# A change to a kernel

A Trainium2 kernel in raw Bass. Each change is traced through the code before it is run; then its result is given, and at the end why.

## The inputs

From the reference program:

~~~python
kernel_name = 'mk_perceiver_d1_seqx_r4_5c6122'
~~~

The reference program's inputs, by name, type and shape:

~~~text
x: float32 [8, 64, 256]
ctx_1024: float32 [8, 1601, 256]
L0_xattn_Wq: float32 [256, 256]
L0_xattn_bq: float32 [256]
L0_xattn_Wk: float32 [256, 256]
L0_xattn_bk: float32 [256]
L0_xattn_Wv: float32 [256, 256]
L0_xattn_bv: float32 [256]
L0_xattn_Wo: float32 [256, 256]
L0_xattn_bo: float32 [256]
L0_attn_key: float32 [4, 512, 256]
L0_attn_value: float32 [4, 512, 256]
L0_attn_in_proj_weight: float32 [768, 256]
L0_attn_out_proj_weight: float32 [256, 256]
L0_ffn_Wg: float32 [256, 8]
L0_ffn_bg: float32 [8]
L0_ffn_W1: float32 [8, 256, 1024]
L0_ffn_b1: float32 [8, 1024]
L0_ffn_W2: float32 [8, 1024, 256]
L0_ffn_b2: float32 [8, 256]
~~~

## The kernel

This version passes the check below. Parts that the changes do not touch are left out, as marked.

~~~python
from contextlib import ExitStack
import concourse.bass as bass
from concourse import mybir
F32 = mybir.dt.float32
F32R = mybir.dt.float32r
BF16 = mybir.dt.bfloat16
ACT = mybir.ActivationFunctionType
ALU = mybir.AluOpType
AX = mybir.AxisListType
P = 128
B, Q, D = 8, 64, 256
S = 1601
H, DK = 16, 16
DC = D // P
HG = P // DK
G = H // HG
PAIRS = HG // 2
TOK = B * Q
TT = TOK // P
KT = -(-S // P)
ROWS = [min(P, S - P * k) for k in range(KT)]
CW = 402
CH = [0, 400, 800, S - CW]
NC = len(CH)
EDGE = [0] + [c + CW for c in CH]
ROW_TILES = 2
RT = P // ROW_TILES
RH = HG // ROW_TILES
E, HID = 8, 1024
HC = HID // P
EPS = 1e-5
SCALE = 0.25
FAR = -1e30
STEPS = 2 * KT
CONST_DMAS, LATE_DMAS = 2, 6
CONSTS_MADE = 4
RING = 5
TILE_LINKS = 23
K_UNITS = G * NC
PIECES = 4
PIECE = DC * HID // PIECES
K_AT = {k: [k] for k in range(K_UNITS)}
V_AT = {2: [0, 1]} | {k: [k - 1] for k in range(3, KT)}
def in_order(counts):
    return {k: range(sum(n for j, n in counts.items() if j < k), sum(n for j, n in counts.items() if j <= k))
            for k in counts}
M_PAIRS = K_UNITS * PAIRS // ROW_TILES
M_AT = in_order({1: 2, 2: 1, 3: 2, 4: 1, 5: 2, 6: 2, 7: 1, 8: 2, 9: 2, 10: 1})
SPLIT_AT = {2: (1, 3), 6: (2, 0), 8: (2, 1), 10: (2, 2)}
FIRST_K = {0: [0, 1], 1: [2, 3], 2: [4, 5], 3: [6, 7]}
FIRST_V = {1: [0], 2: [1], 3: [2, 3], 4: [4, 5], 5: [6, 7], 6: [8, 9], 7: [10], 8: [11]}
FIRST_M = in_order({1: 2, 2: 2, 3: 3, 4: 3, 5: 2, 6: 2, 7: 2})
FIRST_SPLIT = {0: [(0, 0), (0, 1)], 1: [(0, 2)], 2: [(0, 3)], 5: [(1, 0)], 7: [(1, 1)], 8: [(1, 2)]}
FIRST_STEPS = 10
SHIFT_AT = KT - 1
LAST_V_AT = 1
CHAIN_AT = {3: ["y1"], 5: ["xt1"], 6: ["qk", "v"], 8: ["s0"], 10: ["st00", "st01"], 12: ["s1"], 13: ["st10", "st11"],
            15: ["o0"], 16: ["o1"], 19: ["y2"], 21: ["xt2"], 22: ["router"], 24: ["gt"], 25: ["b2"]}
CHAIN_AT_LAST = {2: ["y1"], 4: ["xt1"], 5: ["qk", "v"], 7: ["s0"], 8: ["st00", "st01"], 10: ["s1"],
                 11: ["st10", "st11"], 12: ["o0", "o1"], 14: ["y2"], 16: ["xt2"], 17: ["router"], 19: ["gt"],
                 20: ["b2"]}
CHAIN_ALONE = {0: ["y1"], 2: ["xt1"], 3: ["qk", "v"], 5: ["s0", "s1"], 6: ["st00", "st01"], 7: ["st10", "st11"],
               8: ["o0"], 9: ["o1"], 11: ["y2"], 13: ["xt2"], 14: ["router"], 16: ["gt"], 17: ["b2"]}
SPLIT_W_AT = [5, 6, 7, 8, 9, 10, 11, 12]
FIRST_EXPERT_AT = [1, 2, 4, 7, 8, 10, 11, 12]
HALF = TT // 2
AFTER_WEIGHING = {"V", "VL"}
def both_tiles(pairs):
    return [("M", ROW_TILES * u + r) for u in pairs for r in range(ROW_TILES)]
READ_BY_ACT = {"v", "V", "VL", "X", "xt1", "qk", "st00", "st01", "st10", "st11", "xt2", "router", "gt"}
class Units:
    def __init__(self, before, batch_after, chain, own=True, after_shift=len(V_AT[SHIFT_AT])):
        chain = chain or {}
        self.chain = chain
        self.after_shift = after_shift
        self.before = before
        self.at = {}
        self.ahead = {}
        order = []
        for s in range(STEPS):
            bi, k = divmod(s, KT)
            self.ahead[s], row = step_units(k, own, batch_after > bi, chain.get(s, []))
            self.at[s] = []
            for kind, u in row:
                self.at[s].append((len(order), kind, u))
                order.append(kind)
        self.by_act = [k in READ_BY_ACT for k in order]
    def counts(self, n):
        a = sum(self.by_act[:n])
        return n, a, n - a
    def total(self):
        return self.counts(len(self.by_act))
    def wait_filled(self, eng, sem, n):
        eng.wait_ge(sem, self.before[0] + n + 1)
    def wait_read_act(self, eng, by_act, kind):
        n = next(n for s in range(STEPS) for n, k, _ in self.at[s] if k == kind)
        eng.wait_ge(by_act, self.before[1] + self.counts(n + 1)[1])
    def wait_shift(self, eng, by_act, bi):
        if bi == 0:
            eng.wait_ge(by_act, self.before[1] - self.after_shift)
        else:
            n = max(n for s in range(KT) for n, kind, _ in self.at[s] if kind == "X")
            eng.wait_ge(by_act, self.before[1] + self.counts(n + 1)[1])
    def wait_keys(self, eng, by_dve, bi):
        if bi == 0:
            eng.wait_ge(by_dve, self.before[2])
        else:
            n = max(n for s in range(KT) for n, kind, _ in self.at[s] if kind == "K")
            eng.wait_ge(by_dve, self.before[2] + self.counts(n + 1)[2])
    def wait_free(self, eng, by_act, by_dve, n):
        if n < RING:
            if n == 0 and not (isinstance(self.before[1], int) and self.before[1] == 0):
                eng.wait_ge(by_act, self.before[1])
                eng.wait_ge(by_dve, self.before[2])
            return
        a, d = self.counts(n - RING + 1)[1:]
        if self.by_act[n - RING]:
            eng.wait_ge(by_act, self.before[1] + a)
        else:
            eng.wait_ge(by_dve, self.before[2] + d)
def alternate(a, b):
    row = []
    while a or b:
        row += a[:1] + b[:1]
        a, b = a[1:], b[1:]
    return row
def step_units(k, own, following, chain):
    m = both_tiles(M_AT.get(k, [])) if following else []
    if following and k == SHIFT_AT:
        m = [("X", g) for g in range(G)]
    others = [("K", u) for u in K_AT.get(k, [])] if following else []
    others += [(c, 0) for c in chain]
    row = m + others
    ahead = len(m[:ROW_TILES])
    row += [("VL", KT - 1)] if own and k == LAST_V_AT else []
    row += [("V", u) for u in V_AT.get(k, [])] if following else []
    return ahead, row
def unit_of_max(u):
    c, rest = divmod(u, G * PAIRS)
    g, rest = divmod(rest, PAIRS)
    i, r = divmod(rest, ROW_TILES)
    width = EDGE[c + 1] - EDGE[c]
    return c, g, r * (PAIRS // ROW_TILES) + i, width + width % 2
def add(a, b, times=1):
    return tuple(x + times * y for x, y in zip(a, b))
def runs():
    prologue = Units((0, 0, 0), 0, None, False)
    order = []
    for s in range(FIRST_STEPS):
        others = [("K", u) for u in FIRST_K.get(s, [])] + [("V", u) for u in FIRST_V.get(s, [])]
        row = alternate([[o] for o in others], [both_tiles([u]) for u in FIRST_M.get(s, [])])
        row = [u for part in row for u in part]
        if s == FIRST_STEPS - 1:
            row = [("X", g) for g in range(G)]
        prologue.at[s] = [(len(order) + i, *r) for i, r in enumerate(row)]
        order += [kind for kind, _ in row]
    prologue.by_act = [k in READ_BY_ACT for k in order]
    first = Units(prologue.total(), 2, None, after_shift=0)
    start = add(first.before, first.total())
    middle_total = Units(start, 2, CHAIN_AT).total()
    def middle(t):
        return Units(add(start, middle_total, t - 1), 2, CHAIN_AT)
    last = Units(add(start, middle_total, TT - 2), 1, CHAIN_AT_LAST)
    tail = Units(add(last.before, last.total()), 0, CHAIN_ALONE, False)
    return prologue, first, middle, last, tail
PROLOGUE, FIRST, MIDDLE, LAST, TAIL = runs()
def perceiver_kernel(nc, x, ctx_t, w_t, wg_t, biases, bo_row, bg_row, w1, b1, w2, b2, eye, masks, causal, out):
    stack = ExitStack()
    with stack:
        def sem(name):
            return stack.enter_context(nc.semaphore(name))
        def sb(name, shape, dt=F32, where=stack):
            return where.enter_context(nc.sbuf_tensor(name, shape, dt))
        ident = sb("ident", [P, P])
        ones_bf = sb("ones_bf", [P, P], BF16)
        ident_bf = sb("ident_bf", [P, P], BF16)
        ones_f = sb("ones_f", [P, P])
        zero = sb("zero", [P, 1])
        neg_half = sb("neg_half", [P, TT])
        unused = sb("unused", [P, 1])
# ... lines 181 to 208 left out
        masked = sb("masked", [P, G * PAIRS, Q])
        own = masked[:, 0:2 * G, :]
        odd = masked[:, 2 * G:4 * G, :]
        neg_max2 = sb("neg_max2", [P, G * PAIRS])
# ... lines 213 to 225 left out
        with attn:
# ... lines 227 to 232 left out
            ctx_hi = sb("ctx_hi", [P, DC, S], F32R, attn)
# ... lines 234 to 236 left out
            for i in range(2):
                k_hi.append(sb(f"k_hi{i}", [P, G, S], F32R, attn))
                k_lo.append(sb(f"k_lo{i}", [P, G, S], F32R, attn))
            v_sb = sb("v_sb", [P, KT * D], F32, attn)
            probs = sb("probs", [P, 2, G * 512], F32, attn)
            prob_sum = sb("prob_sum", [P, G * 512], F32, attn)
# ... lines 243 to 264 left out
        bank = stack.enter_context(nc.psum_tensor("bank", [P, 8, 512], F32))
        UNIT, O = ROW_TILES, 7
# ... lines 267 to 285 left out
        ctx_hi_done = sem("ctx_hi_done")
        ctx_lo_done = sem("ctx_lo_done")
# ... lines 288 to 319 left out
        def chunk_of_all(e, c):
            return (e + 1) * HC + c
        def is_first(b):
            return isinstance(b, int) and b == 0
        def sum_probabilities(engine, eng, b, k, s):
            n = b * KT + k
            eng.wait_ge(exp_done, n + 1)
            if k == 0:
                if not is_first(b):
                    eng.wait_ge(denom_done, b)
                acc = zero[:, 0:1].broadcast_to([P, G * 512])
            else:
                eng.wait_ge(summed, n)
                acc = prob_sum[0:ROWS[k], :]
            engine.tensor_tensor(prob_sum[0:ROWS[k], :], probs[0:ROWS[k], s % 2, :], acc[0:ROWS[k]],
                                 ALU.add).then_inc(summed, 1)
        @block.sync
        def _(sp):
            sp.dma_start(x_all[:, :, :], x).then_inc(x_in, 16)
            def load(b, c):
                if not (is_first(b) and c < 2):
                    sp.wait_ge(ctx_lo_done, b * NC + c - 1)
                sp.dma_start(ctx_raw[:, c % 2, :, 0:EDGE[c + 1] - EDGE[c]],
                             ctx_t[b, :, :, EDGE[c]:EDGE[c + 1]]).then_inc(ctx_in[c % 2], 16)
            def load_expert(e, i):
                sp.dma_start(raw_sb[i][:, 0], w1[e]).then_inc(w_in[i], 16)
                sp.dma_start(raw_sb[i][:, 1], w2[e]).then_inc(w_in[i], 16)
# ... lines 347 to 358 left out
            with sp.Fori(1, TT) as t:
                for bi in range(2):
                    for c in range(NC):
                        load(2 * t + bi, c)
            sp.wait_ge(scores_done, (B - 1) * KT + LAST_V_AT + 2)
            load_expert(0, 0)
            sp.wait_ge(denom_done, B)
# ... lines 366 to 374 left out
        def _(pool):
# ... lines 376 to 383 left out
            def inverse_root(n, width=1):
                pool.wait_ge(stats_ready, n)
                nc.gpsimd.tensor_tensor(rstd[:, 0:width], var_eps[:, 0:width], neg_half[:, 0:width],
                                        ALU.pow).then_inc(rstd_ready, 1)
# ... lines 388 to 390 left out
            def tile(t, more, chain):
                for s in range(STEPS):
                    bi, k = divmod(s, KT)
                    b = 2 * t + bi
                    if not more == bi == 1:
                        sum_probabilities(nc.gpsimd, pool, b, k, s)
                    if "y1" in chain.get(s, []):
                        inverse_root(2 * t)
                    if "y2" in chain.get(s, []):
                        inverse_root(2 * t + 1)
# ... lines 401 to 407 left out
        def _(act):
            def split_hi(b, c):
                act.wait_ge(ctx_in[c % 2], 16 * (2 * b + c // 2 + 1))
                nc.scalar.activation(ctx_hi[:, :, EDGE[c]:EDGE[c + 1]], ctx_raw[:, c % 2, :, 0:EDGE[c + 1] - EDGE[c]],
                                     ACT.Copy).then_inc(ctx_hi_done, 1)
            def unit(units, n, kind, u, t, b, parity):
                if kind == "M" or kind in ("y1", "s0", "s1", "o0", "o1", "y2", "b2"):
                    return
                src = bank[:, UNIT + n % RING, :]
                units.wait_filled(act, filled, n)
                if kind == "K":
                    c, g = divmod(u, G)
                    nc.scalar.activation(k_hi[parity][:, g, EDGE[c]:EDGE[c + 1]], src[:, EDGE[c] - CH[c]:CW],
                                         ACT.Identity, bias=bias_sb[:, 1, g:g + 1]).then_inc(k_hi_done, 1)
                elif kind in ("V", "VL"):
                    nc.scalar.activation(v_sb[0:ROWS[u], u * D:u * D + D], src[0:ROWS[u], 0:D],
                                         ACT.Copy).then_inc(read_act, 1)
                elif kind == "X":
                    nc.scalar.activation(shift_rows[:, parity, u, :], src, ACT.Copy,
                                         scale=1.0 / RT).then_inc(read_act, 1)
                elif kind == "xt1":
                    nc.scalar.activation(xn_t[:, :, :].rearrange("p c n -> p (c n)"), src[:, 0:D],
                                         ACT.Copy).then_inc(read_act, 1)
                elif kind == "qk":
                    nc.scalar.activation(k2_t[:, :, :], src[:, G * P:2 * G * P].rearrange("p (g n) -> p g n", g=G),
                                         ACT.Copy)
                    nc.scalar.activation(q2_t[:, :, :], src[:, 0:G * P].rearrange("p (g n) -> p g n", g=G),
                                         ACT.Copy, scale=SCALE).then_inc(read_act, 1)
                elif kind == "v":
                    nc.scalar.activation(v2[:, :], src[:, 0:D], ACT.Copy).then_inc(read_act, 1)
                elif kind.startswith("st"):
                    bi, g = int(kind[2]), int(kind[3])
                    rows = slice(bi * Q, bi * Q + Q)
                    nc.scalar.activation(probs2[rows, g * 512:g * 512 + 512], src[rows, :], ACT.Exp)\
                        .then_inc(read_act, 1)
                elif kind == "xt2":
                    nc.scalar.activation(xn_t[:, :, :].rearrange("p c n -> p (c n)"), src[:, 0:D],
                                         ACT.Copy).then_inc(read_act, 1)
                    act.wait_ge(read_act, units.before[1] + units.counts(n + 1)[1])
                    nc.scalar.activation(xn2_hi[:, :, bass.ds(t * P, P)], xn_t[:, :, :], ACT.Copy)\
                        .then_inc(xn2_hi_done, 1)
                elif kind == "router":
                    act.wait_ge(negmax_ready, t + 1)
                    nc.scalar.activation(logits[:, :], src[:, 0:E], ACT.Exp, bias=row_max[:, :],
                                         accum_out=row_sum[:, :]).then_inc(read_act, 1)
                elif kind == "gt":
                    nc.scalar.activation(gates_t[:, :], src[0:E, 0:P], ACT.Copy).then_inc(read_act, 1)
            def step(units, s, t, b, parity):
                for late in (False, True):
                    for n, kind, u in units.at[s]:
                        if (kind in AFTER_WEIGHING) == late and not (kind == "X" and units is not PROLOGUE):
                            unit(units, n, kind, u, t, b, parity)
            def prepare(k):
                for b, c in FIRST_SPLIT.get(k, []) if k else []:
                    split_hi(b, c)
                step(PROLOGUE, k, 0, 0, 0)
            for b, c in FIRST_SPLIT[0]:
                split_hi(b, c)
            act.wait_ge(consts_in, CONST_DMAS * 16)
            act.wait_ge(consts_made, CONSTS_MADE)
            act.wait_ge(xt_psum, 1)
            nc.scalar.activation(xn_all_t[:, :, :], bank[:, 0:DC, :], ACT.Copy).then_inc(xt_ready, 1)
            prepare(0)
            act.wait_ge(q_psum, 1)
            for g in range(G):
                nc.scalar.activation(q_hi[:, :, g, :], bank[:, g, :].rearrange("p (b q) -> p b q", b=B),
                                     ACT.Identity, bias=bias_sb[:, 0, g:g + 1]).then_inc(q_hi_done, 1)
            for k in range(1, FIRST_STEPS):
                prepare(k)
            def split_w(i, count, j):
                w, part = divmod(j, PIECES)
                if j == 0:
                    act.wait_ge(w_in[i], count)
                at = slice(part * PIECE, part * PIECE + PIECE)
                nc.scalar.activation(w_hi[i][:, w, at], raw_sb[i][:, w, at], ACT.Copy).then_inc(w_hi_done, 1)
            def gelu(e, c, n, at, width, wait):
                act.wait_ge(h_psum, n + 1)
                if wait:
                    act.wait_ge(h_split, n - 1)
                nc.scalar.activation(h_raw[:, c % 2, 0:width], bank[:, at, 0:width],
                                     ACT.Gelu, bias=b1_sb[:, bass.ds(e, 1), c:c + 1].rearrange("p a b -> p (a b)"))\
                    .then_inc(h_ready, 1)
            def tile(t, units, more):
                for s in range(STEPS):
                    bi, k = divmod(s, KT)
                    b = 2 * t + bi
                    n = b * KT + k
                    if k == SHIFT_AT:
                        for m, kind, u in units.at[s][:units.ahead[s]]:
                            unit(units, m, kind, u, t - 1, b + 1, (bi + 1) % 2)
                    act.wait_ge(scores_done, n + 1)
                    if not (is_first(b) and k < 2):
                        act.wait_ge(pv_done, n - 1)
                        act.wait_ge(summed, n - 1)
                    nc.scalar.activation(probs[0:ROWS[k], s % 2, :].rearrange("p (g n) -> p g n", g=G),
                                         bank[0:ROWS[k], 0:ROW_TILES, :], ACT.Exp,
                                         scale=SCALE).then_inc(exp_done, 1)
                    step(units, s, t - 1, b + 1, (bi + 1) % 2)
                    if more == bi == 1 and k in SPLIT_W_AT:
                        split_w(0, 32, SPLIT_W_AT.index(k))
                    if k in SPLIT_AT and (more == 2 or more > bi and SPLIT_AT[k][0] == 1):
                        split_hi(b + SPLIT_AT[k][0], SPLIT_AT[k][1])
            tile(0, FIRST, 2)
            with act.Fori(1, TT - 1) as t:
# ... lines 512 to 514 left out
            for s in range(STEPS):
                for m, kind, u in TAIL.at[s]:
                    unit(TAIL, m, kind, u, TT - 1, B, 0)
                if s in FIRST_EXPERT_AT:
                    c = FIRST_EXPERT_AT.index(s)
                    gelu(0, c, c, c % 2, HALF * P, c >= 2)
            def experts(p, more):
                for i in range(2):
                    e = 2 * p + i
                    for c in range(HC):
                        gelu(e, c, chunk_of_all(e, c), c % 4, HALF * P if is_first(p) and i == 0 else TOK, True)
                        if i == 0 or more:
                            if c == PIECES and not (is_first(p) and i == 0):
                                act.wait_ge(y_chunk, chunk_of_all(e, 0))
                            split_w((i + 1) % 2, 32 * (p + 1 + i), c)
            experts(0, True)
            with act.Fori(1, E // 2 - 1) as p:
                experts(p, True)
            experts(E // 2 - 1, False)
        @block.vector
        def _(dve):
            links = [0, 0]
            def link(ins):
                links[0] += 1
                ins.then_inc(dve_step, 1)
                dve.wait_ge(dve_step, links[1] + links[0])
            def statistics(src, at=0):
                link(nc.vector.bn_stats(stats[:, at, :], src))
                nc.vector.memset(unused[:, :], 0.0)
                link(nc.vector.bn_aggr(mean_var[:, at, :], stats[:, at, :]))
            def normalize(dst, src, n, done, at=0):
                dve.wait_ge(rstd_ready, n)
                nc.vector.tensor_scalar(dst, src, mean_var[:, at, 0:1], rstd[:, at:at + 1], ALU.subtract,
                                        ALU.mult).then_inc(done, 1)
            def split_lo(b, c):
                dve.wait_ge(ctx_hi_done, b * NC + c + 1)
                nc.vector.tensor_tensor(ctx_lo[:, :, EDGE[c]:EDGE[c + 1]], ctx_raw[:, c % 2, :, 0:EDGE[c + 1] - EDGE[c]],
                                        ctx_hi[:, :, EDGE[c]:EDGE[c + 1]].bitcast(F32),
                                        ALU.subtract).then_inc(ctx_lo_done, 1)
            def own_heads(src, read, count):
                both = src.rearrange("p (w s q) -> p w s q", w=2 * G, s=2)
                link(nc.vector.tensor_scalar(odd, both[:, :, 1, :], mask_sb[:, HG + 1:HG + 2], None, ALU.mult))
                nc.vector.scalar_tensor_tensor(out=own, in0=both[:, :, 0, :], scalar=mask_sb[:, HG:HG + 1],
                                               in1=odd, op0=ALU.mult, op1=ALU.add).then_inc(read, 1)
                dve.wait_ge(read, count)
            def divide_heads(dst, done):
                link(nc.vector.reciprocal(own[:, G:2 * G, :], own[:, G:2 * G, :]))
                nc.vector.tensor_tensor(dst, own[:, 0:G, :], own[:, G:2 * G, :], ALU.mult).then_inc(done, 1)
            def on_diagonal(dst, values, done):
                nc.vector.tensor_tensor(dst, ident[:, :].unsqueeze(1).broadcast_to([P, G * PAIRS, P]),
                                        values.unsqueeze(2).broadcast_to([P, G * PAIRS, P]), ALU.mult).then_inc(done, 1)
            def spread_own_queries(bi, dst):
                nc.vector.tensor_tensor(
                    dst[:, :, :, :], q2_t[:, :, bi * Q:bi * Q + Q].unsqueeze(2).broadcast_to([P, G, HG, Q]),
                    mask_sb[:, 0:HG].unsqueeze(1).unsqueeze(3).broadcast_to([P, G, HG, Q]),
                    ALU.mult).then_inc(qbd2_ready, 1)
            def spread_queries(b, parity):
                mask = row_mask[:, :].unsqueeze(1).unsqueeze(3).broadcast_to([P, G, RH, Q])
                for part, dst in ((q_hi, qbd_hi), (q_lo, qbd_lo)):
                    values = part[:, bass.ds(b, 1)].rearrange("p b g q -> p (b g) q").bitcast(F32)
                    ins = nc.vector.tensor_tensor(dst[:, parity], values.unsqueeze(2).broadcast_to([P, G, RH, Q]),
                                                  mask, ALU.mult)
                ins.then_inc(qbd_ready, 1)
            def unit(units, n, kind, u, t, b, parity):
                src = bank[:, UNIT + n % RING, :]
                if kind == "K":
                    c, g = divmod(u, G)
                    dve.wait_ge(k_hi_done, b * K_UNITS + u + 1)
                    nc.vector.scalar_tensor_tensor(
                        out=k_lo[parity][:, g, EDGE[c]:EDGE[c + 1]], in0=src[:, EDGE[c] - CH[c]:CW],
                        scalar=bias_sb[:, 1, g:g + 1], in1=k_hi[parity][:, g, EDGE[c]:EDGE[c + 1]].bitcast(F32),
                        op0=ALU.add, op1=ALU.subtract).then_inc(read_dve, 1)
                elif kind == "router":
                    units.wait_filled(dve, filled, n)
                    nc.vector.tensor_reduce(row_max[:, :], src[:, 0:E], AX.X, ALU.max, negate=True)\
                        .then_inc(negmax_ready, 1)
                elif kind == "xt2":
                    dve.wait_ge(xn2_hi_done, t + 1)
                    nc.vector.tensor_tensor(xn2_lo[:, :, bass.ds(t * P, P)], xn_t[:, :, :],
                                            xn2_hi[:, :, bass.ds(t * P, P)].bitcast(F32), ALU.subtract)
                if kind in READ_BY_ACT or kind == "K":
                    return
                units.wait_filled(dve, filled, n)
                if kind == "M":
                    c, g, j, width = unit_of_max(u)
                    nc.vector.tensor_reduce(maxes[:, g * PAIRS + j, c:c + 1], src[:, 0:width], AX.X,
                                            ALU.max).then_inc(read_dve, 1)
                elif kind in ("y1", "y2"):
                    x_tile = x_all[:, bass.ds(t, 1), :].rearrange("p a n -> p (a n)")
                    nc.vector.tensor_tensor(x1[:, :], src[:, 0:D], x_tile if kind == "y1" else x1[:, :],
                                            ALU.add).then_inc(read_dve, 1)
                elif kind in ("s0", "s1"):
                    nc.vector.tensor_tensor(masked[:, :, :], src.rearrange("p (n k) -> p n k", k=Q),
                                            causal_sb[:, :].unsqueeze(1).broadcast_to([P, G * PAIRS, Q]),
                                            ALU.add).then_inc(read_dve, 1)
                elif kind in ("o0", "o1"):
                    bi = int(kind[1])
                    own_heads(src, read_dve, units.before[2] + units.counts(n + 1)[2])
                    divide_heads(o2_t[:, :, bi * Q:bi * Q + Q], o2_ready)
                elif kind == "b2":
                    x_tile = x_all[:, bass.ds(t, 1), :].rearrange("p a n -> p (a n)")
                    nc.vector.tensor_tensor(x_tile, x1[:, :], src[:, 0:D], ALU.add).then_inc(read_dve, 1)
                    nc.vector.memset(unused[:, :], 0.0).then_inc(tile_done, 1)
            def after_units(units, s, *kinds):
                for n, kind, _ in units.at[s]:
                    if kinds and kind not in kinds:
                        continue
                    if kind in ("y1", "y2", "s0", "s1"):
# ... lines 623 to 627 left out
                    elif kind in ("s0", "s1"):
                        link(nc.vector.tensor_reduce(neg_max2[:, :], masked[:, :, :], AX.X, ALU.max, negate=True))
                        on_diagonal((shift2_alone if units is TAIL and kind == "s1" else shift2)[:, :, :],
                                    neg_max2[:, :], shift2_ready)
            def route(units, t):
# ... lines 633 to 646 left out
            def chain_between(units, s, t):
# ... lines 648 to 652 left out
                if "qk" in before:
                    units.wait_read_act(dve, read_act, "qk")
                    spread_own_queries(0, qbd2)
                    if units is TAIL:
                        spread_own_queries(1, qbd2_alone)
                if "st01" in before and units is not TAIL:
                    units.wait_read_act(dve, read_act, "st01")
                    spread_own_queries(1, qbd2)
# ... lines 661 to 675 left out
            def find_shift():
                link(nc.vector.tensor_reduce(neg_max[:, :], maxes[:, :, :], AX.X, ALU.max, negate=True))
                on_diagonal(shift[:, :, :], neg_max[:, :], shift_ready)
            def prepare(k):
                for b, c in FIRST_SPLIT.get(k, []):
                    split_lo(b, c)
                if k == FIRST_STEPS - 1:
                    dve.wait_ge(read_dve, PROLOGUE.total()[2])
                    find_shift()
                for n, kind, u in PROLOGUE.at[k]:
                    unit(PROLOGUE, n, kind, u, 0, 0, 0)
# ... lines 687 to 706 left out
            def split_w(i, n, j):
                w, part = divmod(j, PIECES)
                at = slice(part * PIECE, part * PIECE + PIECE)
                dve.wait_ge(w_hi_done, n + 1)
                nc.vector.tensor_tensor(w_lo[i][:, w, at], raw_sb[i][:, w, at], w_hi[i][:, w, at].bitcast(F32),
                                        ALU.subtract).then_inc(w_split, 1)
            def tile(t, units, more, chain):
                for s in range(STEPS):
                    bi, k = divmod(s, KT)
                    b = 2 * t + bi
                    if more == bi == 1:
                        sum_probabilities(nc.vector, dve, b, k, s)
                    if k == 0 and more > bi:
                        if not is_first(b):
                            dve.wait_ge(scores_done, b * KT)
                        spread_queries(b + 1, (bi + 1) % 2)
                    if k == 1 and not is_first(b):
                        dve.wait_ge(denom_done, b)
                        at = (bi + 1) % 2 * Q
                        own_heads(bank[:, O, :], o_read, b)
                    if k == SHIFT_AT - 1 and more > bi:
                        n = max(n for j in range(s) for n, kind, _ in units.at[j] if kind == "M")
                        dve.wait_ge(read_dve, units.before[2] + units.counts(n + 1)[2])
                        find_shift()
                    for m, kind, u in units.at[s]:
                        unit(units, m, kind, u, t - 1, b + 1, (bi + 1) % 2)
                    if k == 1 and not is_first(b):
                        divide_heads(o_t[:, :, at:at + Q], o_ready)
                    after_units(units, s)
                    if chain:
                        chain_between(units, s, t - 1)
                    if k - 1 in SPLIT_AT and (more == 2 or more > bi and SPLIT_AT[k - 1][0] == 1):
                        split_lo(b + SPLIT_AT[k - 1][0], SPLIT_AT[k - 1][1])
                    if more == bi == 1 and k in SPLIT_W_AT:
                        split_w(0, SPLIT_W_AT.index(k), SPLIT_W_AT.index(k))
# ... lines 742 to 753 left out
            def gated_sum(e, first, last, at):
                for t in range(first, last):
                    ins = nc.vector.scalar_tensor_tensor(
                        out=x_all[:, t, :], in0=bank[:, at + t // 2, (t % 2) * D:(t % 2) * D + D],
                        scalar=gates[:, t, bass.ds(e, 1)], in1=x_all[:, t, :], op0=ALU.mult, op1=ALU.add)
                ins.then_inc(y_taken, 1)
            def split_h(c, n, width, wait):
                dve.wait_ge(h_ready, n + 1)
                if wait:
                    dve.wait_ge(y_chunk, n - 3)
                link(nc.vector.tensor_copy(h_hi[:, c % 4, 0:width], h_raw[:, c % 2, 0:width]))
                nc.vector.tensor_tensor(h_lo[:, c % 4, 0:width], h_raw[:, c % 2, 0:width],
                                        h_hi[:, c % 4, 0:width].bitcast(F32), ALU.subtract).then_inc(h_split, 1)
# ... lines 767 to 779 left out
            def experts(p, more):
                for i in range(2):
                    e = 2 * p + i
                    half = is_first(p) and i == 0
                    for c in range(HC):
                        split_h(c, chunk_of_all(e, c), HALF * P if half else TOK, True)
                        if i == 0 or more:
                            split_w((i + 1) % 2, (e + 1) * 2 * PIECES + c, c)
                        if c == 2 and not half:
                            dve.wait_ge(y_chunk, chunk_of_all(e, 0))
                            gated_sum(e - 1, HALF if is_first(p) else 0, TT, 4 + 2 * ((i + 1) % 2))
            experts(0, True)
            start = links[0]
            per = 2 * HC
            with dve.Fori(1, E // 2 - 1) as p:
                links[0] = start
                links[1] = (p - 1) * per
                experts(p, True)
            links[:] = [start + (E // 2 - 2) * per, 0]
            experts(E // 2 - 1, False)
            dve.wait_ge(y_chunk, chunk_of_all(E, 0))
            gated_sum(E - 1, 0, TT, 6)
        @block.tensor
        def _(pe):
            def split_product(dst, pairs, start=True, stop=True, **more):
                n = 0
                for (a_hi, a_lo), (b_hi, b_lo) in pairs:
                    for lhs, rhs in ((a_hi, b_hi), (a_hi, b_lo), (a_lo, b_hi)):
                        n += 1
                        last = nc.tensor.matmul(dst, lhs, rhs, start=(start and n == 1),
                                                stop=(stop and n == 3 * len(pairs)), **more)
                return last
            def weigh_heads(dst_bank, at, lhs, p_rows, start, stop, place):
                for g in range(G):
                    for j in range(PAIRS):
                        m = place(g, j)
                        ins = nc.tensor.matmul(dst_bank[32 * j:32 * j + 32, (at + g) * P:(at + g + 1) * P], lhs(g, j),
                                               p_rows[:, m * P:(m + 1) * P],
                                               start=(start and g == 0), stop=stop, skip_group_check=True)
                return ins
            def by_group(g, j):
                return g * PAIRS + j
            def by_row_tile(g, j):
                r, i = divmod(j, PAIRS // ROW_TILES)
                return (r * G + g) * (PAIRS // ROW_TILES) + i
            def transposes(dst):
                for c in range(DC):
                    ins = nc.tensor.transpose(dst[:, c * P:c * P + P], xn[:, c * P:c * P + P], ident[:, :])
                return ins
            def unit(units, n, kind, u, t, b, parity):
                dst = bank[:, UNIT + n % RING, :]
                units.wait_free(pe, read_act, read_dve, n)
# ... lines 832 to 837 left out
                elif kind == "X":
                    if u == 0:
                        pe.wait_ge(shift_ready, b + 1)
                    ins = nc.tensor.matmul(dst[:, :], ones_bf[:, :],
                                           shift[:, u * PAIRS:(u + 1) * PAIRS].rearrange("p j c -> p (j c)"),
                                           start=True, stop=True)
                elif kind in ("V", "VL"):
                    keys = slice(u * P, u * P + ROWS[u])
                    if kind == "V":
# ... lines 847 to 850 left out
                elif kind == "M":
# ... lines 852 to 857 left out
                    ins = nc.tensor.matmul(dst[:, 0:width],
                                           qbd_hi[rows, parity, g, 2 * i:2 * i + 2, :].rearrange("p s q -> p (s q)"),
                                           k_hi[parity][rows, g, EDGE[c + 1] - width:EDGE[c + 1]],
                                           start=True, stop=True)
                elif kind == "y1":
                    pe.wait_ge(o_ready, 2 * t + 2)
                    for g in range(G):
                        nc.tensor.matmul(dst[:, 0:D], o_t[:, g, :], w_sb[:, 1, g, :], start=(g == 0), stop=False)
                    ins = nc.tensor.matmul(dst[:, 0:D], ones_f[0:1, :], bo_all[:, :], start=False, stop=True)
                elif kind == "xt1":
                    pe.wait_ge(xn1_ready, t + 1)
# ... lines 869 to 881 left out
                elif kind in ("s0", "s1"):
                    bi = int(kind[1])
                    own_queries = qbd2_alone if units is TAIL and bi else qbd2
                    pe.wait_ge(qbd2_ready, 2 * t + bi + 1)
                    units.wait_read_act(pe, read_act, "qk")
                    for g in range(G):
                        for j in range(PAIRS):
                            m = g * PAIRS + j
                            ins = nc.tensor.matmul(dst[:, m * Q:m * Q + Q],
                                                   own_queries[:, g, 2 * j:2 * j + 2, :].rearrange("p s q -> p (s q)"),
                                                   k2_t[:, g, bi * Q:bi * Q + Q], start=True, stop=True)
                elif kind.startswith("st"):
                    bi, g = int(kind[2]), int(kind[3])
                    pe.wait_ge(shift2_ready, 2 * t + bi + 1)
                    half = dst[bi * Q:bi * Q + Q, :]
                    own_queries, shifts = (qbd2_alone, shift2_alone) if units is TAIL and bi else (qbd2, shift2)
                    nc.tensor.matmul(half, k2_t[:, g, bi * Q:bi * Q + Q], own_queries[:, g].rearrange("p h q -> p (h q)"),
                                     start=True, stop=False)
                    nc.tensor.matmul(half, ones_bf[:, 0:Q],
                                     shifts[:, g * PAIRS:(g + 1) * PAIRS].rearrange("p j c -> p (j c)"),
                                     start=False, stop=False)
                    ins = nc.tensor.matmul(half, causal_bf[:, :], ident_bf[:, :].unsqueeze(1).broadcast_to([P, PAIRS, P]),
                                           start=False, stop=True)
                elif kind in ("o0", "o1"):
                    bi = int(kind[1])
                    rows = slice(bi * Q, bi * Q + Q)
                    units.wait_read_act(pe, read_act, f"st{bi}1")
                    nc.tensor.matmul(dst[:, 0:E], ones_bf[:, :], ident_bf[:, 0:E], start=True, stop=True)
                    weigh_heads(dst, 0, lambda g, j: v2[rows, g * P + 32 * j:g * P + 32 * j + 32], probs2[rows, :],
                                True, True, by_group)
                    ins = weigh_heads(dst, G, lambda g, j: ones_f[rows, 0:32], probs2[rows, :], False, True,
                                      by_group)
                elif kind == "y2":
# ... lines 915 to 921 left out
                elif kind == "router":
                    units.wait_read_act(pe, read_act, "xt2")
                    for c in range(DC):
                        nc.tensor.matmul(dst[:, 0:E], xn_t[:, c, :], wg_sb[:, c, :], start=(c == 0), stop=False)
                    ins = nc.tensor.matmul(dst[:, 0:E], ones_f[0:1, :], bg_sb[:, :], start=False, stop=True)
                elif kind == "gt":
                    pe.wait_ge(gates_ready, t + 1)
                    ins = nc.tensor.transpose(dst[0:E, 0:P], gate_tile[:, :], ident[:, :])
                elif kind == "b2":
                    units.wait_read_act(pe, read_act, "gt")
                    ins = nc.tensor.matmul(dst[:, 0:D], gates_t[:, :], b2_sb[:, :], start=True, stop=True)
                ins.then_inc(filled, 1)
            def scores(units, b, bi, k):
                n = b * KT + k
                rows = ROWS[k]
                if not (is_first(b) and k == 0):
                    pe.wait_ge(exp_done, n)
                if k == 0:
# ... lines 940 to 942 left out
                for g in range(G):
                    for part in range(4):
                        for r in range(ROW_TILES):
                            at = slice(RT * r, RT * r + RT)
                            if part < 3:
                                stays = (k_hi, k_hi, k_lo)[part][bi][at, g, keys]
                                moves = (qbd_hi, qbd_lo, qbd_hi)[part][at, bi, g].rearrange("p h q -> p (h q)")
                            else:
                                stays = ones_bf[at, 0:rows]
                                moves = shift_rows[at, bi, g, r * RH * Q:(r + 1) * RH * Q]
# ... lines 953 to 955 left out
            def weigh(b, bi, k):
                n = b * KT + k
                buf = (KT * bi + k) % 2
                pe.wait_ge(exp_done, n + 1)
                if k == 0 and not is_first(b):
                    pe.wait_ge(o_read, b)
                rows = slice(0, ROWS[k])
                weigh_heads(bank[:, O, :], 0, lambda g, j: v_sb[rows, k * D + g * P + 32 * j:k * D + g * P + 32 * j + 32],
                            probs[rows, buf, :], k == 0, k == KT - 1, by_row_tile).then_inc(pv_done, 1)
            def denominators(b):
                pe.wait_ge(summed, (b + 1) * KT)
                weigh_heads(bank[:, O, :], G, lambda g, j: ones_f[:, 0:32], prob_sum[:, :], False, True,
                            by_row_tile).then_inc(denom_done, 1)
            def prepare(k):
                for n, kind, u in PROLOGUE.at[k]:
                    unit(PROLOGUE, n, kind, u, 0, 0, 0)
            pe.wait_ge(consts_in, CONST_DMAS * 16)
            pe.wait_ge(consts_made, CONSTS_MADE)
            pe.wait_ge(xn_ready, TT)
            for t in range(TT):
                for c in range(DC):
                    ins = nc.tensor.transpose(bank[:, c, t * P:t * P + P], xn_all[:, t, c * P:c * P + P], ident[:, :])
            ins.then_inc(xt_psum, 1)
            pe.wait_ge(kv_weights_split, 2)
            prepare(0)
            pe.wait_ge(weights_in, 48)
            pe.wait_ge(xt_ready, 1)
            for g in range(G):
                for c in range(DC):
                    ins = nc.tensor.matmul(bank[:, g, :], w_sb[:, 0, c, g * P:g * P + P], xn_all_t[:, c, :],
                                           start=(c == 0), stop=(c == DC - 1))
            ins.then_inc(q_psum, 1)
            for c in range(DC):
                ins = nc.tensor.matmul(bank[0:1, O, 0:D], bias_sb[:, 2, c:c + 1], w_sb[:, 1, c, :], start=(c == 0),
                                       stop=(c == DC - 1))
            ins.then_inc(bo_psum, 1)
            for k in range(1, FIRST_STEPS):
                prepare(k)
            def tile(t, units):
                for s in range(STEPS):
                    bi, k = divmod(s, KT)
                    b = 2 * t + bi
                    if k == 2:
                        weigh(b, bi, 0)
                    for n, kind, u in units.at[s][:units.ahead[s]]:
                        unit(units, n, kind, u, t - 1, b + 1, (bi + 1) % 2)
                    scores(units, b, bi, k)
                    if k == 1 and not is_first(b):
                        denominators(b - 1)
                    for n, kind, u in units.at[s][units.ahead[s]:]:
                        if kind not in AFTER_WEIGHING:
                            unit(units, n, kind, u, t - 1, b + 1, (bi + 1) % 2)
                    if k == 0 and not is_first(b):
                        weigh(b - 1, (bi + 1) % 2, KT - 1)
                    if k >= 2:
                        weigh(b, bi, k - 1)
                    for n, kind, u in units.at[s]:
                        if kind in AFTER_WEIGHING:
                            unit(units, n, kind, u, t - 1, b + 1, (bi + 1) % 2)
            pe.wait_ge(late_in, LATE_DMAS * 16)
            tile(0, FIRST)
            with pe.Fori(1, TT - 1) as t:
                tile(t, MIDDLE(t))
            tile(TT - 1, LAST)
            weigh(B - 1, 1, KT - 1)
            denominators(B - 1)
            def hidden(i, c, at, first, last):
                w = [part[i][:, 0, :].rearrange("p (d n) -> p d n", d=DC) for part in (w_hi, w_lo)]
                cols, toks = slice(c * P, c * P + P), slice(first * P, last * P)
                split_product(bank[:, at, 0:(last - first) * P],
                              [((w[0][:, d, cols], w[1][:, d, cols]), (xn2_hi[:, d, toks], xn2_lo[:, d, toks]))
                               for d in range(DC)]).then_inc(h_psum, 1)
            def output(i, c, n, at, first, last):
                pe.wait_ge(h_split, n + 1)
                cols = slice(c * D, c * D + D)
                for t in range(first, last):
                    toks = slice((t - first) * P, (t - first) * P + P)
                    ins = split_product(bank[:, at + t // 2, (t % 2) * D:(t % 2) * D + D],
                                        [((h_hi[:, c % 4, toks], h_lo[:, c % 4, toks]),
                                          (w_hi[i][:, 1, cols], w_lo[i][:, 1, cols]))],
                                        start=(c == 0 and t % 2 == 0), stop=(c == HC - 1), skip_group_check=True)
                ins.then_inc(y_chunk, 1)
            for s in range(STEPS):
                for n, kind, u in TAIL.at[s]:
                    unit(TAIL, n, kind, u, TT - 1, B, 0)
                if s in FIRST_EXPERT_AT:
                    c = FIRST_EXPERT_AT.index(s)
                    if c == 0:
                        pe.wait_ge(w_split, 2 * PIECES)
                        pe.wait_ge(tile_done, HALF)
                    if c >= 2:
                        pe.wait_ge(h_ready, c - 1)
                    hidden(0, c, c % 2, 0, HALF)
                    if c > 0:
                        output(0, c - 1, c - 1, O, 0, HALF)
                elif s == FIRST_EXPERT_AT[-1] + 1:
                    output(0, HC - 1, HC - 1, O, 0, HALF)
            pe.wait_ge(tile_done, TT)
            pe.wait_ge(h_ready, HC)
            pe.wait_ge(y_taken, 1)
            def experts(p):
                for i in range(2):
                    e = 2 * p + i
                    half = is_first(p) and i == 0
                    for c in range(HC):
                        n = chunk_of_all(e, c)
                        if c == 0 and not half:
                            pe.wait_ge(w_split, e * 2 * PIECES + PIECES)
                        if not half or c >= 4:
                            pe.wait_ge(h_ready, n - 3)
                        hidden(i, c, c % 4, HALF if half else 0, TT)
                        if c >= 2:
                            if c == 2 and not half:
                                pe.wait_ge(w_split, e * 2 * PIECES + 2 * PIECES)
                            if c == 2 and not is_first(p):
                                pe.wait_ge(y_taken, e)
                            output(i, c - 2, n - 2, 4 + 2 * i, HALF if half else 0, TT)
                        elif not half:
                            output((i + 1) % 2, HC + c - 2, n - 2, 4 + 2 * ((i + 1) % 2),
                                   HALF if is_first(p) else 0, TT)
            experts(0)
            with pe.Fori(1, E // 2) as p:
# ... lines 1078 to 1080 left out
def kernel(**a):
# ... lines 1082 to 1084 left out
    def t(w):
        w = np.asarray(w)
        return w.T.reshape(DC, P, -1).transpose(1, 0, 2)
# ... lines 1088 to 1092 left out
    biases = np.stack([f["L0_xattn_" + n].reshape(DC, P).T for n in ("bq", "bk", "bv")], 1)
    row = np.arange(P)
    head = (row[:, None] // DK == np.arange(HG)[None]).astype(np.float32)
    parity = (row[:, None] // DK % 2 == np.arange(2)[None]).astype(np.float32)
    hidden = np.where(np.arange(Q)[None] > (row % Q)[:, None], np.float32(FAR), np.float32(0))
    arrays = {
        "x": f["x"].reshape(TT, P, D).transpose(1, 0, 2),
# ... lines 1100 to 1104 left out
        "b2": f["L0_ffn_b2"],
        "eye": np.eye(P, dtype=np.float32), "masks": np.concatenate([head, parity], 1), "causal": hidden,
    }
    nc = bacc.Bacc("TRN2", target_bir_lowering=False, num_devices=1)
    args, feeds = [], {}
    for name, v in arrays.items():
        v = np.ascontiguousarray(v)
        feeds["in_" + name] = v
        args.append(nc.dram_tensor("in_" + name, v.shape, mybir.dt.from_np(v.dtype), kind="ExternalInput").ap())
    out = nc.dram_tensor("result", (P, TT, D), F32, kind="ExternalOutput").ap()
# ... lines 1115 to 1118 left out
~~~

## The check

Each version is built for the chip and then run in the instruction-level simulator with its race detector on. The run must end, and the outputs must be finite and agree with the reference within bounds. A version can fail by a data race, a semaphore race, a deadlock, NaN or inf, wrong values, a read of memory that it has not written, or a refusal by the build. The simulator fills memory that was never written with NaN and refuses most reads of bytes that still belong to an earlier tile.

## Change 1, to the kernel above

~~~diff
--- before.py
+++ after.py
@@ -40,19 +40,20 @@
 PIECES = 4
 PIECE = DC * HID // PIECES
 K_AT = {k: [k] for k in range(K_UNITS)}
-V_AT = {2: [0, 1]} | {k: [k - 1] for k in range(3, KT)}
+V_AT = {3: [0, 1]} | {k: [k - 2] for k in range(4, KT)}
 def in_order(counts):
     return {k: range(sum(n for j, n in counts.items() if j < k), sum(n for j, n in counts.items() if j <= k))
             for k in counts}
 M_PAIRS = K_UNITS * PAIRS // ROW_TILES
 M_AT = in_order({1: 2, 2: 1, 3: 2, 4: 1, 5: 2, 6: 2, 7: 1, 8: 2, 9: 2, 10: 1})
-SPLIT_AT = {2: (1, 3), 6: (2, 0), 8: (2, 1), 10: (2, 2)}
+SPLIT_AT = {2: (1, 3), 6: (2, 0), 8: (2, 1), 11: (2, 2)}
 FIRST_K = {0: [0, 1], 1: [2, 3], 2: [4, 5], 3: [6, 7]}
-FIRST_V = {1: [0], 2: [1], 3: [2, 3], 4: [4, 5], 5: [6, 7], 6: [8, 9], 7: [10], 8: [11]}
+FIRST_V = {1: [0], 2: [1], 3: [2, 3], 4: [4, 5], 5: [6, 7], 6: [8, 9], 7: [10]}
 FIRST_M = in_order({1: 2, 2: 2, 3: 3, 4: 3, 5: 2, 6: 2, 7: 2})
 FIRST_SPLIT = {0: [(0, 0), (0, 1)], 1: [(0, 2)], 2: [(0, 3)], 5: [(1, 0)], 7: [(1, 1)], 8: [(1, 2)]}
 FIRST_STEPS = 10
 SHIFT_AT = KT - 1
+OWN_V = {0: 11, 1: 12}
 LAST_V_AT = 1
 CHAIN_AT = {3: ["y1"], 5: ["xt1"], 6: ["qk", "v"], 8: ["s0"], 10: ["st00", "st01"], 12: ["s1"], 13: ["st10", "st11"],
             15: ["o0"], 16: ["o1"], 19: ["y2"], 21: ["xt2"], 22: ["router"], 24: ["gt"], 25: ["b2"]}
@@ -64,7 +65,6 @@
 SPLIT_W_AT = [5, 6, 7, 8, 9, 10, 11, 12]
 FIRST_EXPERT_AT = [1, 2, 4, 7, 8, 10, 11, 12]
 HALF = TT // 2
-AFTER_WEIGHING = {"V", "VL"}
 def both_tiles(pairs):
     return [("M", ROW_TILES * u + r) for u in pairs for r in range(ROW_TILES)]
 READ_BY_ACT = {"v", "V", "VL", "X", "xt1", "qk", "st00", "st01", "st10", "st11", "xt2", "router", "gt"}
@@ -132,7 +132,7 @@
     others += [(c, 0) for c in chain]
     row = m + others
     ahead = len(m[:ROW_TILES])
-    row += [("VL", KT - 1)] if own and k == LAST_V_AT else []
+    row += [("VL", OWN_V[k])] if own and k in OWN_V else []
     row += [("V", u) for u in V_AT.get(k, [])] if following else []
     return ahead, row
 def unit_of_max(u):
@@ -453,10 +453,9 @@
                 elif kind == "gt":
                     nc.scalar.activation(gates_t[:, :], src[0:E, 0:P], ACT.Copy).then_inc(read_act, 1)
             def step(units, s, t, b, parity):
-                for late in (False, True):
-                    for n, kind, u in units.at[s]:
-                        if (kind in AFTER_WEIGHING) == late and not (kind == "X" and units is not PROLOGUE):
-                            unit(units, n, kind, u, t, b, parity)
+                for n, kind, u in units.at[s]:
+                    if not (kind == "X" and units is not PROLOGUE):
+                        unit(units, n, kind, u, t, b, parity)
             def prepare(k):
                 for b, c in FIRST_SPLIT.get(k, []) if k else []:
                     split_hi(b, c)
@@ -1003,15 +1002,11 @@
                     if k == 1 and not is_first(b):
                         denominators(b - 1)
                     for n, kind, u in units.at[s][units.ahead[s]:]:
-                        if kind not in AFTER_WEIGHING:
-                            unit(units, n, kind, u, t - 1, b + 1, (bi + 1) % 2)
+                        unit(units, n, kind, u, t - 1, b + 1, (bi + 1) % 2)
                     if k == 0 and not is_first(b):
                         weigh(b - 1, (bi + 1) % 2, KT - 1)
                     if k >= 2:
                         weigh(b, bi, k - 1)
-                    for n, kind, u in units.at[s]:
-                        if kind in AFTER_WEIGHING:
-                            unit(units, n, kind, u, t - 1, b + 1, (bi + 1) % 2)
             pe.wait_ge(late_in, LATE_DMAS * 16)
             tile(0, FIRST)
             with pe.Fori(1, TT - 1) as t:
~~~

### Trace

1. The diff, hunk by hunk.
- `V_AT` becomes {3: [0, 1], 4: [2], ..., 12: [10]}. It moves the V units of the next batch, which touch `v_sb`, ring banks 2 to 6, `filled` and `read_act`.
- `SPLIT_AT` moves (2, 2) from step 10 to step 11. This touches `ctx_hi`, `ctx_lo`, `ctx_raw`, `ctx_hi_done` and `ctx_lo_done`.
- `FIRST_V` loses 8: [11], so prologue row 8 is empty.
- `OWN_V = {0: 11, 1: 12}` is new.
- `AFTER_WEIGHING` goes.
- `step_units` emits `("VL", OWN_V[k])`: value chunk 11 at step 0 and chunk 12 at step 1 of the own batch.
- The ACT `step` becomes one pass in row order.
- The PE `tile` issues V and VL before the `weigh` calls of the step.

2. Sizes: KT = 13, STEPS = 26, EDGE = [0, 402, 802, 1202, 1601]. Each batch needs value chunks 0 to 12. V_AT gives 0 to 10, OWN_V gives 11 and 12. For batch 0, `FIRST_V` gives 0 to 10 and FIRST, with own=True, gives 11 and 12. LAST has own=True, so batch 7 gets both at s = 13 and 14. TAIL has own=False and no batch. Every chunk is written exactly once per batch.

3. Does a V unit overwrite a `v_sb` chunk that the current batch still needs? V now stands before `weigh(b, bi, k - 1)`. At k = 3 the units are V0 and V1. `weigh(b, bi, 0)` was issued at the head of step 2 and `weigh(b, bi, 1)` at its end. At k = 4, V2 follows the weigh of 2 in step 3. At k = 12, V10 follows the weigh of 10 in step 11. ACT writes only after `units.wait_filled(act, filled, n)`, and the Trainium skill's TensorE page states that MATMULs start and complete in program order. The increment on the V matmul therefore covers the earlier weigh, which is what the shift from k - 1 to k - 2 provides.

4. The same question for the own chunks. VL 11 is issued at step 0, before `weigh(b - 1, (bi + 1) % 2, KT - 1)`. That weigh reads chunk 12, columns 3072 to 3327; VL 11 writes columns 2816 to 3071. The weigh of 11 for b - 1 was issued at step 12 of the previous batch. VL 12 comes at step 1, after the weigh of 12 in step 0. No live chunk is overwritten.

5. Are the values there in time? `weigh` carries no `read_act` wait; for k > 0 it carries only `pe.wait_ge(exp_done, n + 1)`. The weigh of 11 waits for the exp of step 11; ACT wrote chunk 11 in step 0. The weigh of 12 waits for the exp of step 12, long after the copy in step 1. Chunk 10 is copied in step 12 of the previous batch. ScalarE's queue is strict FIFO, but is that a completion order? The gap is larger here than it was for chunk 11 before, and intermediate evidence exists: ring reuse makes PE wait `read_act` past each such copy within a few units. For chunk 11 at unit n, unit n + 5 waits the count that includes it. In LAST, units after VL 12 are y2, xt2, router, gt, b2; xt2 at s = 16, and `wait_read_act` for xt2 at the router, has a count past both VL copies. The router is at s = 17, before the weigh of 11 at s = 25. This holds.

6. Is context overwritten before the V units read it? Chunk 0 (keys 0 to 401) is read by V0 to V3. `split_hi` of (2, 0) follows ACT's units of step 6, which wait `filled` of V4. Chunk 1 (402 to 801) is read up to V6 (768 to 895); step 8 holds V6. Chunk 2 (802 to 1201) is read up to V9 (1152 to 1279). Step 10 holds V8, which would be too early, but the split is now at step 11, which holds V9. Chunk 3 is read by V9, V10, VL 11 (1408 to 1535) and VL 12. Its overwrite is (1, 3) at step 2, after ACT has waited for VL 12 at step 1. All four are ordered by `filled`.

7. `split_lo` runs at k - 1 in `SPLIT_AT`, hence k = 12 for (2, 2), still inside the batch. It waits `ctx_hi_done`, so it inherits step 6. The order of chunks stays 3, 0, 1, 2 on both engines, matching `b * NC + c + 1`. Loading (b + 2, 2) needs the `split_lo` of (b + 2, 0), at step 7. Loading (b + 2, 3) needs (b + 2, 1), at step 9. The next chunk 0 needs (b + 2, 2), at step 12, and is split only at step 6 of the following batch. No load waits for a later step.

8. Prologue: `FIRST_SPLIT` (1, 0) at step 5 follows V3 (step 3), (1, 1) at step 7 follows V6 (step 5), and (1, 2) at step 8 follows V9 (step 6) on ACT. Batch 0's chunk 3 stays until (1, 3) at step 2 of FIRST. Dropping V11 at step 8 leaves row 8 empty; `order` and `by_act` are built from the rows, so counts follow.

9. `after_shift=len(V_AT[SHIFT_AT])` is len([10]) = 1. Row s = 25 of MIDDLE is X0, X1, b2, V10; only V10 adds to `read_act` after X1. `before[1] - 1` is then exactly the count through X1. FIRST uses 0, and the prologue ends with X0, X1. The count agrees.

10. Does ACT's single pass keep the order of `read_act`? In the main rows V and VL already came last, so both loops give the same sequence. In prologue rows `others` lists K before V, and M is skipped. At `SHIFT_AT` the X units run ahead and are skipped in `step`. The sequence is unchanged, so `counts` still describes it.

11. Can PE now stall on a ring slot before a weigh that others need? Step 3 of MIDDLE has M×4, K3, y1, V0, V1. V1 (position 7) waits for M2 (position 2), read by DVE in this step. DVE needs only `filled` there. ACT's exp of step n waits `pv_done` ≥ n - 1, so weigh n - 2, issued in step n - 1. `summed` ≥ n - 1 needs the sum of n - 2, also earlier. For LAST, DVE's own sum waits `exp_done` of the same step, whose scores precede V.

12. Step 0 and 1: at s = 13 the row is K0, st10, st11, VL 11 behind X0, X1, V10. VL 11 waits for X1, read ahead by ACT. At s = 14, the ahead units M0 and M1 wait for V10 and K0; DVE reads K0 before it waits `denom_done` at k = 1. `denominators(b - 1)` follows the scores of k = 1 and precedes VL 12, which waits for M0, read after the `denom_done` wait. In LAST, s = 12 holds X0, X1, o0, o1, V10, then VL 11, y2, VL 12; these wait for X0, X1, o0. At the start of a run, unit 0 waits for all earlier reads. No cycle forms.

13. `sp.wait_ge(scores_done, (B - 1) * KT + LAST_V_AT + 2)` is 94, the scores of step 2 of batch 7. VL 12 is at step 1, so PE has finished its last context read. `LAST_V_AT` is still defined.

14. The V branch's waits are left out (lines 847 to 850), and so are parts of `unit` and the chain functions. What is printed passes `u` through `keys = slice(u * P, u * P + ROWS[u])`, which serves VL 11 (128 rows) as well as VL 12 (65 rows). Shapes and operands are of a kind already used.

15. Weighing: no fault was found. The riskiest access is the overwrite of context chunk 2 for b + 2 against V9, closed by `SPLIT_AT` 11 with ACT's `wait_filled` on V9. Next is V before the weigh, closed by `[k - 2]`. The forecast is that the version passes.

Verdict before the run: it passes the check (chance of passing: 91 in 100).

### Result

The version passed the check. It also gave the right result on a Trainium2 chip.

## Why change 1 passed

A near version failed with a data race:

~~~text
RaceCondition: Single-core race (core 0)
READ(ctx_hi) without proper synchronization with prior op WRITE(ctx_hi) which is Activation instruction #65, but this READ is only synchronized with Activation instructions through #63.
Prior Instruction I-632 : ACT Activation wait:S[ctx_in0]>=96 out=[dt.float32r@ctx_hi_set+802:[[3202, 128], [1601, 2], [1, 400]]] in=[dt.float32@ctx_raw_set:[[1608, 128], [402, 2], [1, 400]], 0, 1, 0] func=ActivationFunctionType.Copy  update:S[ctx_hi_done]++1
[cut]
~~~

From that version to this one:

~~~diff
--- before.py
+++ after.py
@@ -47,5 +47,5 @@
 M_PAIRS = K_UNITS * PAIRS // ROW_TILES
 M_AT = in_order({1: 2, 2: 1, 3: 2, 4: 1, 5: 2, 6: 2, 7: 1, 8: 2, 9: 2, 10: 1})
-SPLIT_AT = {2: (1, 3), 6: (2, 0), 8: (2, 1), 10: (2, 2)}
+SPLIT_AT = {2: (1, 3), 6: (2, 0), 8: (2, 1), 11: (2, 2)}
 FIRST_K = {0: [0, 1], 1: [2, 3], 2: [4, 5], 3: [6, 7]}
 FIRST_V = {1: [0], 2: [1], 3: [2, 3], 4: [4, 5], 5: [6, 7], 6: [8, 9], 7: [10]}
~~~

The change issues each value unit of the next batch one step later: `V_AT` gives `k - 2`, so V9 moves from step 10 to step 11. V9 takes keys 1152 to 1279, and context chunk 2 is columns 802 to 1201, so V9 is that chunk's last value reader. ACT overwrites the chunk with the one for `b + 2` in `split_hi`, which it runs after `step`. There `units.wait_filled(act, filled, n)` has waited for every V of the step. With `11: (2, 2)`, that wait covers V9.

The near version kept `10: (2, 2)`, where ACT has waited only as far as V8. Its message names the write `ctx_hi_set+802`, 400 columns, with `wait:S[ctx_in0]>=96`. By `16 * (2 * b + c // 2 + 1)` this is b = 2, c = 2, the split that tile 0 makes during batch 0. The message does not name the reading instruction; likely it is V9's matmul for batch 1. In the kernel before the change, step 10 held V9, so the same entry was safe.

The rule comes from the code: a chunk's split must come no earlier than the step of its last V. The message confirms it. The chip run passed too.

The trace in hindsight. The forecast was right. Step 6 decided it: "Step 10 holds V8, which would be too early".
Step 5 is false in "The gap is larger here than it was for chunk 11 before": chunk 11 was copied in step 12 of the previous batch and now in step 0, one step nearer its weigh. It is also false in "units after VL 12 are y2": in LAST, y2 stands before VL 12 in the row of s = 14.
Step 12 is false in "VL 11 waits for X1": the row of s = 12 is X0, X1, s1, V10, so five units before VL 11 stands s1, read by DVE. No cycle follows from it.
Step 11 is false for k = 2 in "issued in step n - 1": the weigh of chunk 0, for which that exp waits, is issued at the head of step 2 itself. It stands before that step's scores and units, so no cycle follows from this either.
Step 14 left the V branch's unprinted waits open; the pass settles them for the simulator.

To carry over. When a schedule moves the last reader of a buffer chunk to a later step, recompute which unit last touches each chunk from its column range, and check that the overwrite comes after the wait on that unit.
